# Reordering the tensor-engine tail for the last two batches, with the low-rank update split into halves

A Trainium2 kernel in raw Bass, reviewed for correctness before it was run.

## The reference

~~~python
import numpy as np
import jax
import jax.numpy as jnp
def _softmax(x, axis=-1):
    return jax.nn.softmax(x, axis=axis)
def _gelu(x):
    return jax.nn.gelu(x, approximate=True)
def _silu(x):
    return jax.nn.silu(x)
def _sigmoid(x):
    return jax.nn.sigmoid(x)
def _layernorm(x, axis=-1, eps=1e-05):
    m = jnp.mean(x, axis=axis, keepdims=True)
    v = jnp.var(x, axis=axis, keepdims=True)
    return (x - m) / jnp.sqrt(v + eps)
def _scatter_add(tgt, idx, src, axis=0):
    return tgt.at[idx].add(src)
def _segment_sum(src, seg, n):
    return jax.ops.segment_sum(src, seg, n)
kernel_name = 'mk_adaln_ffn_d1_seqx_r8_a91e5d'
def setup_inputs(seed: int=0):
    np.random.seed(seed)
    _w = jnp.asarray
    def _rec_inputs():
        import jax
        import jax.numpy as jnp
        _rk = jax.random.key(seed)
        x = -7.109e-05 + 0.9999 * jax.random.normal(jax.random.fold_in(_rk, 1), (8, 128, 512), jnp.float32)
        _lenS = 128 - jax.random.randint(jax.random.fold_in(_rk, 7), (8,), 0, max(1, 128 // 4) + 1, jnp.int32)
        _lenS2 = 128 - jax.random.randint(jax.random.fold_in(_rk, 8), (8,), 0, max(1, 128 // 4) + 1, jnp.int32)
        itok_B_1_14 = jax.random.randint(jax.random.fold_in(_rk, 11), (8,), 1, 15, jnp.int32)
        return (x, itok_B_1_14)
    x, itok_B_1_14 = _rec_inputs()
    def _L0_cond_setup():
        import jax, jax.numpy as jnp
        import numpy as np
        B, S, D_IN = (8, 256, 512)
        A, D_OUT = (16, 512)
        key = jax.random.key(seed)
        k1, k2, k3 = jax.random.split(key, 3)
        x = jax.random.normal(k1, (B, S, D_IN), dtype=jnp.float32)
        weight = jax.random.normal(k2, (A, D_OUT, D_IN), dtype=jnp.float32) * 0.02
        adapter_ids = jax.random.randint(k3, (B,), 0, A, dtype=jnp.int64)
        return {'x': x, 'weight': weight, 'adapter_ids': adapter_ids}
    _L0_cond_all = _L0_cond_setup()
    _L0_cond_in = {k: v for k, v in _L0_cond_all.items() if k in ('weight',)}
    del _L0_cond_all
    def _L0_ffn_setup():
        import jax, jax.numpy as jnp
        import numpy as np
        IMAGE_START_POS = 34
        Q_START = IMAGE_START_POS + 72 + 1
        Q_END = -1
        LORA_ALPHA = 32
        LORA_RANK = 16
        SCALING = LORA_ALPHA / LORA_RANK
        key = jax.random.key(seed)
        ks = jax.random.split(key, 7)
        B_, S, D, O, E, R = (4, 256, 512, 512, 8, LORA_RANK)
        s = 0.02
        return {'x': jax.random.normal(ks[0], (B_, S, D), jnp.float32), 'W': jax.random.normal(ks[1], (O, D), jnp.float32) * s, 'b': jax.random.normal(ks[2], (O,), jnp.float32) * s, 'A': jax.random.normal(ks[3], (E, R, D), jnp.float32) * s, 'B': jax.random.normal(ks[4], (E, O, R), jnp.float32) * s, 'router_W': jax.random.normal(ks[5], (E, D), jnp.float32) * s, 'router_b': jax.random.normal(ks[6], (E,), jnp.float32) * s}
    _L0_ffn_all = _L0_ffn_setup()
    _L0_ffn_in = {k: v for k, v in _L0_ffn_all.items() if k in ('W', 'b', 'A', 'B', 'router_W', 'router_b')}
    del _L0_ffn_all
    return {'x': x, 'itok_B_1_14': itok_B_1_14, 'L0_cond_weight': _L0_cond_in['weight'], 'L0_ffn_W': _L0_ffn_in['W'], 'L0_ffn_b': _L0_ffn_in['b'], 'L0_ffn_A': _L0_ffn_in['A'], 'L0_ffn_B': _L0_ffn_in['B'], 'L0_ffn_router_W': _L0_ffn_in['router_W'], 'L0_ffn_router_b': _L0_ffn_in['router_b']}
def reference(x, itok_B_1_14, L0_cond_weight, L0_ffn_W, L0_ffn_b, L0_ffn_A, L0_ffn_B, L0_ffn_router_W, L0_ffn_router_b):
    import jax
    import jax.numpy as jnp
    def _L0_cond_ref(x, weight, adapter_ids):
        import jax, jax.numpy as jnp
        import numpy as np
        B, S, D_IN = (8, 256, 512)
        A, D_OUT = (16, 512)
        w = weight[adapter_ids]
        return jnp.einsum('bij,bkj->bik', x, w)
    def _L0_ffn_ref(x, W, b, A, B, router_W, router_b):
        import jax, jax.numpy as jnp
        import numpy as np
        IMAGE_START_POS = 34
        Q_START = IMAGE_START_POS + 72 + 1
        Q_END = -1
        LORA_ALPHA = 32
        LORA_RANK = 16
        SCALING = LORA_ALPHA / LORA_RANK
        x_q = x[:, Q_START:Q_END, :]
        q = x_q.mean(axis=1)
        logits = q @ router_W.T + router_b
        routing = jax.nn.softmax(logits, axis=-1)
        base = x @ W.T + b
        t = jnp.einsum('bsd,erd->bser', x, A)
        lora = jnp.einsum('bser,eor,be->bso', t, B, routing) * SCALING
        return base + lora
    x = x + _L0_ffn_ref(_L0_cond_ref(x, L0_cond_weight, itok_B_1_14), L0_ffn_W, L0_ffn_b, L0_ffn_A, L0_ffn_B, L0_ffn_router_W, L0_ffn_router_b)
    return x
_drawn_inputs = setup_inputs
def setup_inputs(seed=0):
    import zlib
    import numpy as np
    out = dict(_drawn_inputs(seed))
    spreads = {}
    factors = {'L0_ffn_b': 2.909,
     'L0_ffn_A': 4.662,
     'L0_ffn_B': 4.658,
     'L0_ffn_router_W': 8.0,
     'L0_ffn_router_b': 8.0}
    for name, (base, spread) in spreads.items():
        noise = np.random.default_rng([zlib.crc32(name.encode()), seed]).standard_normal(out[name].shape)
        drawn = base * np.exp(spread * noise) if base else spread * noise
        out[name] = jnp.asarray(drawn.astype(out[name].dtype))
    for name, factor in factors.items():
        out[name] = (out[name] * factor).astype(out[name].dtype)
    return out
~~~

## The kernel before

This version passed the check below.

~~~python
from contextlib import ExitStack
import concourse.bass as bass
from concourse import mybir
P = 128
F32 = mybir.dt.float32
F32R = mybir.dt.float32r
BF16 = mybir.dt.bfloat16
ALU = mybir.AluOpType
ACT = mybir.ActivationFunctionType
Q_START, Q_END = 107, 127
LORA_SCALE = 2.0
def adapter_lora_kernel(nc, x, xT, ids, wcT, azwT, bT, bias, rbias, out):
    B, S, D = x.shape
    C = D // P
    NADAPT = wcT.shape[0]
    E = rbias.shape[1]
    ER = bT.shape[0]
    R = ER // E
    TZ = ER + E
    HALF = D // 2
    assert S == P and ER == P and C == 4 and B % 2 == 0 and B >= 8
    with ExitStack() as ctx:
        def sb(name, shape, dt=F32):
            return ctx.enter_context(nc.sbuf_tensor(name, shape, dt))
        def psum(name, banks=()):
            return ctx.enter_context(nc.psum_tensor(name, [P, *banks, D], F32))
        def sem(name):
            return ctx.enter_context(nc.semaphore(name))
        xT_raw = sb("xT_raw", [P, B, C, S])
        wc_raw = sb("wc_raw", [P, B, C, D])
        x_res = sb("x_res", [P, B, D])
        xT_hi = sb("xT_hi", [P, C, S], F32R)
        xT_lo = sb("xT_lo", [P, C, S], F32R)
        wc_hi = sb("wc_hi", [P, C, D], F32R)
        wc_lo = sb("wc_lo", [P, C, D], F32R)
        w_raw = sb("w_raw", [P, C, TZ + D])
        w_hi = sb("w_hi", [P, C, TZ + D], F32R)
        w_lo = sb("w_lo", [P, C, TZ + D], F32R)
        b_raw = sb("b_raw", [P, D])
        b_hi = sb("b_hi", [P, D], F32R)
        b_lo = sb("b_lo", [P, D], F32R)
        bias_bc = sb("bias_bc", [P, D])
        rbias_bc = sb("rbias_bc", [P, E])
        ident = sb("ident", [P, P])
        mean_w = sb("mean_w", [P, P])
        warm = sb("warm", [P, D], BF16)
        y_sb = sb("y_sb", [P, D])
        yT_hi = [sb(f"yT_hi{p}", [P, C, S], F32R) for p in range(2)]
        yT_lo = [sb(f"yT_lo{p}", [P, C, S], F32R) for p in range(2)]
        z_sb = sb("z_sb", [P, E])
        nlogit = sb("nlogit", [P, E])
        nmax = sb("nmax", [P, 1])
        expd = sb("expd", [P, E])
        esum = sb("esum", [P, 1])
        rsum = sb("rsum", [P, 1])
        ts = sb("ts", [P, ER])
        tsT_hi = sb("tsT_hi", [P, S], F32R)
        tsT_lo = sb("tsT_lo", [P, S], F32R)
        o_sb = [sb(f"o_sb{p}", [P, D]) for p in range(2)]
        ps_y = psum("ps_y")
        ps_yT = psum("ps_yT")
        ps_logit = psum("ps_logit")
        ps_tsT = psum("ps_tsT")
        ps_o = [psum(f"ps_o{p}", (2,)) for p in range(2)]
        BASE = slice(TZ, TZ + HALF)
        xT0_in = [sem(f"xT0_in{n}") for n in range(2)]
        wc0_in = [sem(f"wc0_in{c}") for c in range(C)]
        xT_in = [sem(f"xT_in{p}") for p in range(2)]
        wc_in = [[sem(f"wc_in{p}_{h}") for h in range(2)] for p in range(2)]
        x_in = [sem(f"x_in{p}") for p in range(2)]
        w_in = [sem(f"w_in{c}") for c in range(C)]
        b_in = sem("b_in")
        bias_in = sem("bias_in")
        rbias_in = sem("rbias_in")
        stored = [sem(f"stored{p}") for p in range(2)]
        last_stored = sem("last_stored")
        warm_ready = sem("warm_ready")
        ident_zeroed = sem("ident_zeroed")
        ident_ready = sem("ident_ready")
        mean_set = sem("mean_set")
        mean_ready = sem("mean_ready")
        w_hi_ready = sem("w_hi_ready")
        w_lo_ready = sem("w_lo_ready")
        b_hi_ready = sem("b_hi_ready")
        b_lo_ready = sem("b_lo_ready")
        y_done = sem("y_done")
        yT_done = sem("yT_done")
        tzb_done = sem("tzb_done")
        logit_done = sem("logit_done")
        tsT_done = sem("tsT_done")
        o_done = sem("o_done")
        xb_ready = sem("xb_ready")
        y_copied = sem("y_copied")
        yT_hi_ready = sem("yT_hi_ready")
        yT_lo_ready = sem("yT_lo_ready")
        z_copied = sem("z_copied")
        nlogit_ready = sem("nlogit_ready")
        nmax_ready = sem("nmax_ready")
        exp_ready = sem("exp_ready")
        rsum_ready = sem("rsum_ready")
        ts_ready = sem("ts_ready")
        tsT_hi_ready = sem("tsT_hi_ready")
        tsT_lo_ready = sem("tsT_lo_ready")
        o_ready = sem("o_ready")
        xT_hi_ready = sem("xT_hi_ready")
        xT_lo_ready = sem("xT_lo_ready")
        wc_hi_ready = sem("wc_hi_ready")
        wc_lo_ready = sem("wc_lo_ready")
        PAIRS = B // 2
        CH = C // 2
        SPLIT0 = 3
        WARM_UPS, WARM_COPY = 10, 4
        def flat(t):
            return t[:].rearrange("p c s -> p (c s)")
        def half(t, h):
            return t[:, CH * h:CH * (h + 1), :].rearrange("p c s -> p (c s)")
        def halves_split(b, h):
            return 2 * (b - SPLIT0) + h + 1
        def raw_half(b, h):
            return wc_raw[:, bass.ds(b, 1), CH * h:CH * (h + 1), :].rearrange("p b c o -> p (b c o)")
        def raw_x(b):
            return xT_raw[:, bass.ds(b, 1)].rearrange("p b c s -> p (b c s)")
        block = ctx.enter_context(nc.Block())
        @block.sync
        def _(sp):
            def adapter_of(b):
                return sp.value_load(ids[0:1, bass.ds(b, 1)], min_val=0, max_val=NADAPT - 1)
            def load_batch(k, slot, landed):
                b = 2 * k + slot
                a = adapter_of(b)
                if landed is not None:
                    sp.wait_ge(xT_in[slot], 16 * landed)
                    sp.wait_ge(wc_in[slot][0], 16 * landed)
                    sp.wait_ge(wc_in[slot][1], 16 * landed)
                sp.dma_start(raw_x(b), xT[bass.ds(b, 1)].rearrange("b p c s -> (b p) (c s)"))\
                    .then_inc(xT_in[slot], 16)
                for h in range(2):
                    sp.dma_start(raw_half(b, h),
                                 wcT[bass.ds(a, 1), :, CH * h:CH * (h + 1), :].rearrange("a p c o -> (a p) (c o)"))\
                        .then_inc(wc_in[slot][h], 16)
            def load_residual(k, slot):
                b = 2 * k + slot
                if not (isinstance(k, int) and k == 0):
                    sp.wait_ge(x_in[slot], 16 * k)
                sp.dma_start(x_res[:, bass.ds(b, 1)].rearrange("p b d -> p (b d)"),
                             x[bass.ds(b, 1)].rearrange("b s d -> (b s) d")).then_inc(x_in[slot], 16)
            def store(b, slot):
                sp.wait_ge(o_ready, b + 1)
                sp.dma_start(out[bass.ds(b, 1)].rearrange("b s d -> (b s) d"), o_sb[slot][:])\
                    .then_inc(stored[slot], 16)
            a = adapter_of(0)
            for c in range(C):
                if c < 2:
                    part = slice(0, 1) if c == 0 else slice(1, C)
                    sp.dma_start(xT_raw[:, 0, part, :], xT[0, :, part, :]).then_inc(xT0_in[c], 16)
                sp.dma_start(wc_raw[:, 0, c, :], wcT[bass.ds(a, 1), :, c, :].rearrange("a p o -> (a p) o"))\
                    .then_inc(wc0_in[c], 16)
            load_batch(0, 1, None)
            for c in range(C):
                sp.dma_start(w_raw[:, c, :], azwT[:, c, :]).then_inc(w_in[c], 16)
            sp.dma_start(rbias_bc[:], rbias.partition_broadcast(P)).then_inc(rbias_in, 16)
            load_batch(1, 0, None)
            sp.dma_start(b_raw[:], bT).then_inc(b_in, 16)
            load_batch(1, 1, 1)
            sp.dma_start(bias_bc[:], bias.partition_broadcast(P)).then_inc(bias_in, 16)
            load_residual(0, 0)
            load_residual(0, 1)
            with sp.Fori(2, PAIRS) as k:
                for slot in range(2):
                    load_batch(k, slot, k + slot - 1)
                    load_residual(k - 1, slot)
            for slot in range(2):
                load_residual(PAIRS - 1, slot)
            store(B - 3, 1)
            store(B - 2, 0)
            for n in range(2):
                sp.wait_ge(o_ready, B + n)
                sp.dma_start(out[B - 1, :, n * HALF:(n + 1) * HALF], o_sb[1][:, n * HALF:(n + 1) * HALF])\
                    .then_inc(stored[1] if n == 0 else last_stored, 16)
            for slot in range(2):
                sp.wait_ge(stored[slot], 16 * PAIRS)
            sp.wait_ge(last_stored, 16)
        @block.gpsimd
        def _(pool):
            nc.gpsimd.memset(ident[:], 0.0).then_inc(ident_zeroed, 1)
            nc.gpsimd.memset(mean_w[:], 1.0 / (Q_END - Q_START)).then_inc(mean_set, 1)
            pool.wait_ge(ident_zeroed, 1)
            nc.gpsimd.affine_select(out=ident[:], in_=ident[:], compare_op=ALU.not_equal, fill=1.0, base=0,
                                    pattern=[[-1, P]], channel_multiplier=1).then_inc(ident_ready, 1)
            pool.wait_ge(mean_set, 1)
            nc.gpsimd.affine_select(out=mean_w[:], in_=mean_w[:], compare_op=ALU.is_ge, fill=0.0, base=-Q_START,
                                    pattern=[[0, P]], channel_multiplier=1).then_inc(mean_set, 1)
            pool.wait_ge(mean_set, 2)
            nc.gpsimd.affine_select(out=mean_w[:], in_=mean_w[:], compare_op=ALU.is_ge, fill=0.0,
                                    base=Q_END - 1, pattern=[[0, P]],
                                    channel_multiplier=-1).then_inc(mean_ready, 1)
            def lo_x(b):
                pool.wait_ge(xT_hi_ready, b - SPLIT0 + 1)
                nc.gpsimd.tensor_tensor(flat(xT_lo), raw_x(b), flat(xT_hi).bitcast(F32), ALU.subtract)\
                    .then_inc(xT_lo_ready, 1)
            def add_bias(k, slot):
                pool.wait_ge(x_in[slot], 16 * (k + 1))
                pool.wait_ge(bias_in, 16)
                x_b = x_res[:, bass.ds(2 * k + slot, 1)].rearrange("p b d -> p (b d)")
                nc.gpsimd.tensor_tensor(x_b, x_b, bias_bc[:], ALU.add).then_inc(xb_ready, 1)
            with pool.Fori(0, PAIRS - 2) as k:
                for slot in range(2):
                    lo_x(2 * k + slot + SPLIT0)
                    add_bias(k, slot)
            lo_x(B - 1)
            for slot in range(2):
                add_bias(PAIRS - 2, slot)
            for slot in range(2):
                add_bias(PAIRS - 1, slot)
        @block.scalar
        def _(act):
            copy = nc.scalar.copy
            def hi_w(c):
                act.wait_ge(w_in[c], 16)
                copy(w_hi[:, c, :], w_raw[:, c, :]).then_inc(w_hi_ready, 1)
            def copy_y(b):
                act.wait_ge(y_done, b + 1)
                copy(y_sb[:], ps_y[:]).then_inc(y_copied, 1)
            def hi_yT(b, slot):
                act.wait_ge(yT_done, b + 1)
                copy(flat(yT_hi[slot]), ps_yT[:]).then_inc(yT_hi_ready, 1)
            def hi_x(k, slot):
                act.wait_ge(xT_in[slot], 16 * (k + slot))
                copy(flat(xT_hi), raw_x(2 * k + slot)).then_inc(xT_hi_ready, 1)
            def hi_wc(k, slot, h):
                act.wait_ge(wc_in[slot][h], 16 * (k + slot))
                copy(half(wc_hi, h), raw_half(2 * k + slot, h)).then_inc(wc_hi_ready, 1)
            def copy_z(b, bank):
                act.wait_ge(tzb_done, b + 1)
                copy(z_sb[:], bank[:, ER:TZ]).then_inc(z_copied, 1)
            def exponent(b):
                act.wait_ge(nmax_ready, b + 1)
                nc.scalar.activation(expd[:], nlogit[:], ACT.Exp, bias=nmax[:], scale=-1.0,
                                     accum_out=esum[:]).then_inc(exp_ready, 1)
            def hi_tsT(b):
                act.wait_ge(tsT_done, b + 1)
                copy(tsT_hi[:], ps_tsT[:, 0:S]).then_inc(tsT_hi_ready, 1)
            def store(b, slot):
                act.wait_ge(o_ready, b + 1)
                act.dma_start(out[bass.ds(b, 1)].rearrange("b s d -> (b s) d"), o_sb[slot][:])\
                    .then_inc(stored[slot], 16)
            def step(k, slot):
                b = 2 * k + slot
                hi_tsT(b - 1)
                copy_y(b + 1)
                hi_x(k + 1, slot)
                for h in range(2):
                    hi_wc(k + 1, slot, h)
                hi_yT(b + 1, 1 - slot)
                copy_z(b, ps_o[slot][:, 0])
                exponent(b)
                store(b - 1, 1 - slot)
            copy_y(0)
            hi_yT(0, 0)
            hi_w(0)
            hi_w(1)
            copy_y(1)
            hi_w(2)
            hi_w(3)
            hi_yT(1, 1)
            copy_z(0, ps_o[0][:, 0])
            exponent(0)
            act.wait_ge(b_in, 16)
            nc.scalar.mul(b_hi[:], b_raw[:], LORA_SCALE).then_inc(b_hi_ready, 1)
            with act.Fori(0, PAIRS - 2) as k:
                step(k, 1)
                step(k + 1, 0)
            step(PAIRS - 2, 1)
            hi_tsT(B - 3)
            copy_y(B - 1)
            hi_yT(B - 1, 1)
            copy_z(B - 2, ps_o[0][:, 0])
            exponent(B - 2)
            copy_z(B - 1, ps_y)
            hi_tsT(B - 2)
            exponent(B - 1)
            hi_tsT(B - 1)
        @block.vector
        def _(dve):
            tt = nc.vector.tensor_tensor
            def lo_w(c):
                dve.wait_ge(w_hi_ready, c + 1)
                tt(w_lo[:, c, :], w_raw[:, c, :], w_hi[:, c, :].bitcast(F32), ALU.subtract)\
                    .then_inc(w_lo_ready, 1)
            def lo_yT(b, slot):
                dve.wait_ge(yT_hi_ready, b + 1)
                tt(flat(yT_lo[slot]), ps_yT[:], flat(yT_hi[slot]).bitcast(F32), ALU.subtract)\
                    .then_inc(yT_lo_ready, 1)
            def lo_wc(b, h):
                dve.wait_ge(wc_hi_ready, halves_split(b, h))
                tt(half(wc_lo, h), raw_half(b, h), half(wc_hi, h).bitcast(F32), ALU.subtract)\
                    .then_inc(wc_lo_ready, 1)
            def negated_logits(b):
                dve.wait_ge(logit_done, b + 1)
                nc.vector.scalar_tensor_tensor(out=nlogit[:], in0=ps_logit[:, 0:E], scalar=-1.0, in1=rbias_bc[:],
                                               op0=ALU.mult, op1=ALU.subtract).then_inc(nlogit_ready, 1)
                dve.wait_ge(nlogit_ready, b + 1)
                nc.vector.tensor_reduce(nmax[:], nlogit[:], mybir.AxisListType.X, ALU.min).then_inc(nmax_ready, 1)
            def scale_t(b, bank):
                dve.wait_ge(exp_ready, b + 1)
                nc.vector.reciprocal(rsum[:], esum[:]).then_inc(rsum_ready, 1)
                dve.wait_ge(rsum_ready, b + 1)
                nc.vector.scalar_tensor_tensor(
                    out=ts[:].rearrange("p (e r) -> p e r", e=E),
                    in0=bank[:, 0:ER].rearrange("p (e r) -> p e r", e=E), scalar=rsum[:, 0:1],
                    in1=expd[:].unsqueeze(2).to_broadcast([P, E, R]), op0=ALU.mult,
                    op1=ALU.mult).then_inc(ts_ready, 1)
            def lo_tsT(b):
                dve.wait_ge(tsT_hi_ready, b + 1)
                tt(tsT_lo[:], ps_tsT[:, 0:S], tsT_hi[:].bitcast(F32), ALU.subtract).then_inc(tsT_lo_ready, 1)
            def add_residual(k, slot):
                b = 2 * k + slot
                dve.wait_ge(o_done, b + 1)
                dve.wait_ge(xb_ready, b + 1)
                if not (isinstance(k, int) and k == 0):
                    dve.wait_ge(stored[slot], 16 * k)
                tt(o_sb[slot][:].rearrange("p (n h) -> p n h", n=2), ps_o[slot][:, :, BASE],
                   x_res[:, bass.ds(b, 1)].rearrange("p b (n h) -> p (b n) h", n=2), ALU.add)\
                    .then_inc(o_ready, 1)
            def step(k, slot):
                b = 2 * k + slot
                lo_tsT(b - 1)
                lo_wc(b + 2, 0)
                lo_wc(b + 2, 1)
                add_residual(k - 1 + slot, 1 - slot)
                negated_logits(b)
                lo_yT(b + 1, 1 - slot)
                scale_t(b, ps_o[slot][:, 0])
            nc.vector.memset(warm[:], 0.0).then_inc(warm_ready, 1)
            lo_yT(0, 0)
            for c in range(C):
                lo_w(c)
            lo_yT(1, 1)
            dve.wait_ge(rbias_in, 16)
            negated_logits(0)
            scale_t(0, ps_o[0][:, 0])
            dve.wait_ge(b_hi_ready, 1)
            nc.vector.scalar_tensor_tensor(out=b_lo[:], in0=b_raw[:], scalar=LORA_SCALE, in1=b_hi[:].bitcast(F32),
                                           op0=ALU.mult, op1=ALU.subtract).then_inc(b_lo_ready, 1)
            step(0, 1)
            with dve.Fori(1, PAIRS - 1) as k:
                for slot in range(2):
                    step(k, slot)
            lo_tsT(B - 3)
            add_residual(PAIRS - 2, 1)
            lo_yT(B - 1, 1)
            negated_logits(B - 2)
            scale_t(B - 2, ps_o[0][:, 0])
            negated_logits(B - 1)
            lo_tsT(B - 2)
            scale_t(B - 1, ps_y)
            lo_tsT(B - 1)
            add_residual(PAIRS - 1, 0)
            dve.wait_ge(xb_ready, B)
            dve.wait_ge(stored[1], 16 * (PAIRS - 1))
            for n in range(2):
                dve.wait_ge(o_done, B + n)
                half_n = slice(n * HALF, (n + 1) * HALF)
                tt(o_sb[1][:, half_n], ps_o[1][:, n, BASE], x_res[:, B - 1, half_n], ALU.add).then_inc(o_ready, 1)
        @block.tensor
        def _(pe):
            mm = nc.tensor.matmul
            def keep_warm(n):
                for _ in range(n):
                    mm(ps_logit[:], warm[:, 0:P], warm[:], start=True, stop=True)
            def y_raw(b, c):
                last = mm(ps_y[:], xT_raw[:, b, c, :], wc_raw[:, b, c, :], start=(c == 0), stop=(c == C - 1))
                if c == C - 1:
                    last.then_inc(y_done, 1)
            def y_arrived(b, c):
                if c == 0:
                    pe.wait_ge(xT_in[b % 2], 16)
                if c % CH == 0:
                    pe.wait_ge(wc_in[b % 2][c // CH], 16)
            def y_split(b, c):
                if c == 0:
                    pe.wait_ge(xT_lo_ready, b - SPLIT0 + 1)
                if c % CH == 0:
                    pe.wait_ge(wc_lo_ready, halves_split(b, c // CH))
                mm(ps_y[:], xT_hi[:, c, :], wc_hi[:, c, :], start=(c == 0), stop=False)
                mm(ps_y[:], xT_hi[:, c, :], wc_lo[:, c, :], start=False, stop=False)
                last = mm(ps_y[:], xT_lo[:, c, :], wc_hi[:, c, :], start=False, stop=(c == C - 1))
                if c == C - 1:
                    last.then_inc(y_done, 1)
            def transpose_y(b):
                pe.wait_ge(y_copied, b + 1)
                for c in range(C):
                    last = nc.tensor.transpose(ps_yT[:, c * S:(c + 1) * S], y_sb[:, c * P:(c + 1) * P], ident[:])
                last.then_inc(yT_done, 1)
            FIRST = (slice(0, TZ + HALF), 0, slice(0, TZ + HALF))
            SECOND = (slice(TZ + HALF, TZ + D), 1, BASE)
            def products(b, slot, c, parts, banks):
                for stat, mov, n in ((yT_hi, w_hi, 0), (yT_hi, w_lo, 1), (yT_lo, w_hi, 2)):
                    for cols, bank, to in parts:
                        last = mm(banks[:, bank, to], stat[slot][:, c, :], mov[:, c, cols],
                                  start=(c == 0 and n == 0), stop=(c == C - 1 and n == 2))
                return last
            def wait_yT(b):
                pe.wait_ge(yT_hi_ready, b + 1)
                pe.wait_ge(yT_lo_ready, b + 1)
            def logits(b):
                pe.wait_ge(z_copied, b + 1)
                mm(ps_logit[:, 0:E], mean_w[:], z_sb[:], start=True, stop=True).then_inc(logit_done, 1)
            def transpose_t(b):
                pe.wait_ge(ts_ready, b + 1)
                nc.tensor.transpose(ps_tsT[:, 0:S], ts[:], ident[:]).then_inc(tsT_done, 1)
            def lora(b, slot, by_halves=False):
                pe.wait_ge(tsT_hi_ready, b + 1)
                pe.wait_ge(tsT_lo_ready, b + 1)
                for n in range(2):
                    for stat, mov in ((tsT_hi, b_hi), (tsT_hi, b_lo), (tsT_lo, b_hi)):
                        last = mm(ps_o[slot][:, n, BASE], stat[:], mov[:, n * HALF:(n + 1) * HALF], start=False,
                                  stop=False, skip_group_check=True)
                    if by_halves or n == 1:
                        last.then_inc(o_done, 1)
            def step(k, slot, y_ahead=True):
                b = 2 * k + slot
                wait_yT(b)
                if not (isinstance(k, int) and k == 0):
                    pe.wait_ge(o_ready, b - 1)
                products(b, slot, 0, (FIRST, SECOND), ps_o[slot])
                products(b, slot, 1, (FIRST, SECOND), ps_o[slot])
                transpose_y(b + 1)
                lora(b - 1, 1 - slot)
                products(b, slot, 2, (FIRST, SECOND), ps_o[slot])
                products(b, slot, 3, (FIRST, SECOND), ps_o[slot]).then_inc(tzb_done, 1)
                if y_ahead:
                    y_split(b + 2, 0)
                    logits(b)
                    for c in range(1, C):
                        y_split(b + 2, c)
                    transpose_t(b)
            pe.wait_ge(warm_ready, 1)
            keep_warm(WARM_UPS)
            for c in range(C):
                if c < 2:
                    pe.wait_ge(xT0_in[c], 16)
                pe.wait_ge(wc0_in[c], 16)
                y_raw(0, c)
            keep_warm(WARM_COPY)
            pe.wait_ge(ident_ready, 1)
            transpose_y(0)
            for c in range(C):
                y_arrived(1, c)
                y_raw(1, c)
            wait_yT(0)
            for c in range(C):
                pe.wait_ge(w_lo_ready, c + 1)
                last = products(0, 0, c, (FIRST, SECOND), ps_o[0])
                if c == 1:
                    transpose_y(1)
            last.then_inc(tzb_done, 1)
            for c in range(C):
                y_arrived(2, c)
                y_raw(2, c)
                if c == 0:
                    pe.wait_ge(mean_ready, 1)
                    logits(0)
            transpose_t(0)
            pe.wait_ge(b_hi_ready, 1)
            pe.wait_ge(b_lo_ready, 1)
            step(0, 1)
            with pe.Fori(1, PAIRS - 1) as k:
                for slot in range(2):
                    step(k, slot)
            step(PAIRS - 1, 0, y_ahead=False)
            last_slot = 1
            wait_yT(B - 1)
            for c in range(C):
                last = products(B - 1, last_slot, c, ((slice(0, TZ), 0, slice(0, TZ)),),
                                ps_y[:].unsqueeze(1))
            last.then_inc(tzb_done, 1)
            logits(B - 2)
            pe.wait_ge(o_ready, B - 2)
            base = ((slice(TZ, TZ + HALF), 0, BASE), SECOND)
            products(B - 1, last_slot, 0, base, ps_o[last_slot])
            logits(B - 1)
            products(B - 1, last_slot, 1, base, ps_o[last_slot])
            transpose_t(B - 2)
            products(B - 1, last_slot, 2, base, ps_o[last_slot])
            lora(B - 2, 0)
            transpose_t(B - 1)
            products(B - 1, last_slot, 3, base, ps_o[last_slot])
            lora(B - 1, last_slot, by_halves=True)
def kernel(x, itok_B_1_14, L0_cond_weight, L0_ffn_W, L0_ffn_b, L0_ffn_A, L0_ffn_B, L0_ffn_router_W,
           L0_ffn_router_b):
    import numpy as np
    import concourse.bacc as bacc
    from concourse.bass_utils import run_bass_kernel_spmd
    x, wc, w, bias, a, b, rw, rb = (np.asarray(v) for v in (
        x, L0_cond_weight, L0_ffn_W, L0_ffn_b, L0_ffn_A, L0_ffn_B, L0_ffn_router_W, L0_ffn_router_b))
    nb, s, d = x.shape
    c = d // P
    e, r, _ = a.shape
    def contraction_first(m):
        m = np.moveaxis(m.reshape(*m.shape[:-1], c, P), (-1, -2), (-3, -2))
        return np.ascontiguousarray(m)
    arrays = {
        "x": np.ascontiguousarray(x),
        "xT": contraction_first(x),
        "ids": np.ascontiguousarray(np.asarray(itok_B_1_14).reshape(1, nb)),
        "wcT": contraction_first(wc),
        "azwT": contraction_first(np.concatenate([a.reshape(e * r, d), rw, w])),
        "bT": np.ascontiguousarray(b.transpose(0, 2, 1).reshape(e * r, d)),
        "bias": np.ascontiguousarray(bias.reshape(1, d)),
        "rbias": np.ascontiguousarray(rb.reshape(1, e)),
    }
    nc = bacc.Bacc("TRN2", target_bir_lowering=False, num_devices=1)
    args = [nc.dram_tensor(f"in_{n}_dram", v.shape, mybir.dt.from_np(v.dtype), kind="ExternalInput").ap()
            for n, v in arrays.items()]
    out = nc.dram_tensor("out_0_dram", x.shape, F32, kind="ExternalOutput").ap()
    adapter_lora_kernel(nc, *args, out)
    got = run_bass_kernel_spmd(nc, [{f"in_{n}_dram": v for n, v in arrays.items()}], core_ids=[0])
    return got.results[0]["out_0_dram"]
~~~

## The change

The change reschedules the tensor engine's work after the main loop so that the softmax chains of the last two batches start earlier and hide behind base-projection matmuls. Batch B-2 computes its low-rank and router columns with the first output half (`FIRST`) and leaves `SECOND` for later, and `logits` and `transpose_t` are placed between independent products. `lora` is split into `lora_half`, so the first half of the last batch can be finished, added and stored while the second half is still being multiplied.

~~~diff
--- before.py
+++ after.py
@@ -408,18 +408,19 @@
                 mm(ps_logit[:, 0:E], mean_w[:], z_sb[:], start=True, stop=True).then_inc(logit_done, 1)
             def transpose_t(b):
                 pe.wait_ge(ts_ready, b + 1)
                 nc.tensor.transpose(ps_tsT[:, 0:S], ts[:], ident[:]).then_inc(tsT_done, 1)
-            def lora(b, slot, by_halves=False):
+            def lora_half(b, slot, n):
                 pe.wait_ge(tsT_hi_ready, b + 1)
                 pe.wait_ge(tsT_lo_ready, b + 1)
-                for n in range(2):
-                    for stat, mov in ((tsT_hi, b_hi), (tsT_hi, b_lo), (tsT_lo, b_hi)):
-                        last = mm(ps_o[slot][:, n, BASE], stat[:], mov[:, n * HALF:(n + 1) * HALF], start=False,
-                                  stop=False, skip_group_check=True)
-                    if by_halves or n == 1:
-                        last.then_inc(o_done, 1)
-            def step(k, slot, y_ahead=True):
+                for stat, mov in ((tsT_hi, b_hi), (tsT_hi, b_lo), (tsT_lo, b_hi)):
+                    last = mm(ps_o[slot][:, n, BASE], stat[:], mov[:, n * HALF:(n + 1) * HALF], start=False,
+                              stop=False, skip_group_check=True)
+                return last
+            def lora(b, slot):
+                lora_half(b, slot, 0)
+                lora_half(b, slot, 1).then_inc(o_done, 1)
+            def step(k, slot):
                 b = 2 * k + slot
                 wait_yT(b)
                 if not (isinstance(k, int) and k == 0):
                     pe.wait_ge(o_ready, b - 1)
@@ -428,14 +429,13 @@
                 transpose_y(b + 1)
                 lora(b - 1, 1 - slot)
                 products(b, slot, 2, (FIRST, SECOND), ps_o[slot])
                 products(b, slot, 3, (FIRST, SECOND), ps_o[slot]).then_inc(tzb_done, 1)
-                if y_ahead:
-                    y_split(b + 2, 0)
-                    logits(b)
-                    for c in range(1, C):
-                        y_split(b + 2, c)
-                    transpose_t(b)
+                y_split(b + 2, 0)
+                logits(b)
+                for c in range(1, C):
+                    y_split(b + 2, c)
+                transpose_t(b)
             pe.wait_ge(warm_ready, 1)
             keep_warm(WARM_UPS)
             for c in range(C):
                 if c < 2:
@@ -467,27 +467,39 @@
             step(0, 1)
             with pe.Fori(1, PAIRS - 1) as k:
                 for slot in range(2):
                     step(k, slot)
-            step(PAIRS - 1, 0, y_ahead=False)
-            last_slot = 1
+            b, slot = B - 2, 0
+            wait_yT(b)
+            pe.wait_ge(o_ready, b - 1)
+            for c in range(C):
+                if c == CH:
+                    transpose_y(b + 1)
+                    lora(b - 1, 1)
+                last = products(b, slot, c, (FIRST,), ps_o[slot])
+            last.then_inc(tzb_done, 1)
             wait_yT(B - 1)
             for c in range(C):
-                last = products(B - 1, last_slot, c, ((slice(0, TZ), 0, slice(0, TZ)),),
-                                ps_y[:].unsqueeze(1))
+                last = products(B - 1, 1, c, ((slice(0, TZ), 0, slice(0, TZ)),), ps_y[:].unsqueeze(1))
+                if c == CH - 1:
+                    logits(B - 2)
             last.then_inc(tzb_done, 1)
-            logits(B - 2)
+            for c in range(C):
+                products(B - 2, 0, c, (SECOND,), ps_o[0])
+                if c == CH:
+                    logits(B - 1)
+            transpose_t(B - 2)
             pe.wait_ge(o_ready, B - 2)
-            base = ((slice(TZ, TZ + HALF), 0, BASE), SECOND)
-            products(B - 1, last_slot, 0, base, ps_o[last_slot])
-            logits(B - 1)
-            products(B - 1, last_slot, 1, base, ps_o[last_slot])
-            transpose_t(B - 2)
-            products(B - 1, last_slot, 2, base, ps_o[last_slot])
+            for c in range(C):
+                products(B - 1, 1, c, ((slice(TZ, TZ + HALF), 0, BASE),), ps_o[1])
+            transpose_t(B - 1)
             lora(B - 2, 0)
-            transpose_t(B - 1)
-            products(B - 1, last_slot, 3, base, ps_o[last_slot])
-            lora(B - 1, last_slot, by_halves=True)
+            products(B - 1, 1, 0, (SECOND,), ps_o[1])
+            products(B - 1, 1, 1, (SECOND,), ps_o[1])
+            lora_half(B - 1, 1, 0).then_inc(o_done, 1)
+            products(B - 1, 1, 2, (SECOND,), ps_o[1])
+            products(B - 1, 1, 3, (SECOND,), ps_o[1])
+            lora_half(B - 1, 1, 1).then_inc(o_done, 1)
 def kernel(x, itok_B_1_14, L0_cond_weight, L0_ffn_W, L0_ffn_b, L0_ffn_A, L0_ffn_B, L0_ffn_router_W,
            L0_ffn_router_b):
     import numpy as np
     import concourse.bacc as bacc
~~~

## The check

The check is the build for the chip, then a run in the instruction-level simulator with its race detector on. The run must end, and the outputs must be finite and agree with the reference within bounds. The ways it can end:

A. it passes
B. a data race: two accesses to the same memory (SBUF, PSUM or DRAM) that nothing orders, a PSUM bank conflict among them
C. a semaphore race: a wait that different increments can meet, or an increment or clear that is not ordered with a wait and can change what the wait sees
D. deadlock or hang: instructions wait on each other for ever, whether the build finds the cycle, the simulator stops, or the run times out
E. NaN or inf turns up in an output or on the way
F. wrong values: finite, but they differ from the reference by more than the check allows
G. a read of memory that was never written or still holds another tile's data, or an access out of bounds
H. the build refuses the kernel: no space, an operand or instruction that the hardware rules do not allow, or a check of the builder such as low-precision accumulation
I. the chip stops the program with an error

## The review, before the run

Numbers used: B=8, PAIRS=4, C=4, CH=2, TZ=136, HALF=256. Only the PE program changed, so the ACT and DVE tails must still fit it.

**Counts and progress.** `tzb_done` reaches 7 after batch 6's `FIRST` products and 8 after batch 7's `ps_y` products. These match `copy_z(6)` and `copy_z(7)`. `o_done` goes 6 (`lora(5,1)`), 7 (`lora(6,0)`), then 8 and 9 from the halves. DVE waits for 6, 7, 8 and 9.

`logits(6)` needs `z_copied` 7, which needs only `tzb_done` 7. `logits(7)` needs `copy_z(7)`, which follows `exponent(6)`, which follows `logits(6)`. `transpose_t(6)` needs `scale_t(6)`, which precedes `negated_logits(7)` on DVE. No cycle found.

**ps_y.** Batch 7's products overwrite it after `transpose_y(7)` waited for `y_copied` 8. `copy_z(7)` and `scale_t(7)` read after `tzb_done` 8, and nothing writes it later. Safe.

**ps_o banks.** While DVE reads `ps_o[0][:, 0]` for batch 6, PE writes `SECOND` into bank 1. While DVE adds bank 0 of `ps_o[1]`, PE writes bank 1. The Trainium skill's PSUM page makes conflicts a matter of bank and quadrant, so separate banks are safe. Reuse of `ps_o[1]` is held by `pe.wait_ge(o_ready, B - 2)`. Each `start=True` precedes its bank's `lora_half`, so the accumulation is sound.

**ps_logit, z_sb, nlogit, expd, ts.** `copy_z(7)` follows `exponent(6)`, which waits on the `nmax_ready` that follows `logits(6)`. `exponent(7)` follows `hi_tsT(6)`, which waits for `transpose_t(6)`, hence for `scale_t(6)`. `scale_t(7)` follows `lo_tsT(6)`, hence `transpose_t(6)`. Safe.

**ps_tsT.** `transpose_t(7)` now comes before the waits inside `lora(6, 0)`. It still needs `ts_ready` 8, from `scale_t(7)`, which stands after `lo_tsT(6)` on the DVE queue. This relies on DVE order but is ordered.

**tsT_hi and tsT_lo: least trust.** Each is a single buffer: `tsT_hi = sb("tsT_hi", [P, S], F32R)`. The writer is ACT's `hi_tsT(b)`, guarded only by `act.wait_ge(tsT_done, b + 1)`. The reader on PE is `lora(b)`. Overwriting was safe because `lora(b - 1)` stood before `transpose_t(b)` in PE order, so `tsT_done` = b+1 also meant that the previous reader had finished. The loop's `step` keeps that order, and the old tail kept it too: `lora(B - 2, 0)` and then `transpose_t(B - 1)`.

The new tail issues `transpose_t(B - 1)` and then `lora(B - 2, 0)`. When `transpose_t(7)` completes, `tsT_done` becomes 8. ACT has already finished `exponent(7)`, since `ts_ready` 8 depends on it, so it is parked on exactly that value. It starts `copy(tsT_hi[:], ps_tsT[:, 0:S])`.

Meanwhile PE runs the six matmuls of `lora(6, 0)`, four of which read `tsT_hi`. Its waits are `tsT_hi_ready` and `tsT_lo_ready` at least 7, already true and no bar to the overwrite. `lo_tsT(7)` on DVE then writes `tsT_lo`, also unordered with the two matmuls that read it. The only signal from `lora(6, 0)` is `o_done` 7. ACT never waits on it, and DVE waits on it only after `lo_tsT(7)`.

So a PE read and an ACT write of the same SBUF bytes have no ordering path. In time they also fall together: both start as the transpose ends. If the late matmuls picked up batch 7's scores, batch 6 would be wrong too, but the race detector should stop the run before any comparison.

**Numerics, shapes, indices.** The same product terms are accumulated, and slices and destinations match the old tail. `ps_y[:].unsqueeze(1)` is unchanged. No new uninitialised read.

Chances: A 4%, B 89%, C 1%, D 1%, E 0.5%, F 3%, G 0.5%, H 1%, I 0%.

Forecast: B

## The result

The version failed with a data race.

~~~text
RaceCondition: Single-core race (core 0)
WRITE(tsT_hi) without proper synchronization with prior op READ(tsT_hi) which is PE instruction #367, but this WRITE is only synchronized with PE instructions through #362.
Prior Instruction I-1168 :  PE Matmult out=[dt.float32@ps_o0_set+648:[[1024, 128], [1, 256]]] in=[dt.float32r@b_lo_set+256:[[512, 128], [1, 256]], dt.float32r@tsT_hi_set:[[128, 128], [1, 128]]] start_tensor_calc=False stop_tensor_calc=False tile_size=(128, 128) tile_position=(0, 0) 
Current Instruction I-582 : ACT TensorCopy wait:S[tsT_done]>=8 out=[dt.float32r@tsT_hi_set:[[128, 128], [1, 128]]] in=[dt.float32@ps_tsT_set:[[512, 128], [1, 128]]]  update:S[tsT_hi_ready]++1
~~~

## The repair

A later version passed the same check. Against the failing version:

~~~diff
--- before.py
+++ after.py
@@ -490,9 +490,10 @@
             transpose_t(B - 2)
             pe.wait_ge(o_ready, B - 2)
             for c in range(C):
+                if c == C - 1:
+                    lora(B - 2, 0)
+                    transpose_t(B - 1)
                 products(B - 1, 1, c, ((slice(TZ, TZ + HALF), 0, BASE),), ps_o[1])
-            transpose_t(B - 1)
-            lora(B - 2, 0)
             products(B - 1, 1, 0, (SECOND,), ps_o[1])
             products(B - 1, 1, 1, (SECOND,), ps_o[1])
             lora_half(B - 1, 1, 0).then_inc(o_done, 1)
~~~

## Why

The fault is the order of two lines in the new tensor-engine tail, `transpose_t(B - 1)` followed by `lora(B - 2, 0)`. Together with the single buffer `tsT_hi = sb("tsT_hi", [P, S], F32R)`, that order leaves a read and a write of the same bytes unordered.

With B=8, `lora(B - 2, 0)` is batch 6 and reads batch 6's scores from `tsT_hi` and `tsT_lo`. `transpose_t(B - 1)` is batch 7, and its `.then_inc(tsT_done, 1)` brings `tsT_done` to 8. On ACT, `hi_tsT(B - 1)` runs `act.wait_ge(tsT_done, b + 1)` with b=7, so it waits for 8, then copies `ps_tsT[:, 0:S]` over `tsT_hi`. No other wait on ACT orders that copy behind the readers in `lora(6, 0)`.

In code order, PE issues the transpose, then the waits (the same two, once in each half) and six matmuls of `lora(6, 0)`. Once the transpose completes, ACT is free to write while PE may still be reading. The waits on `tsT_hi_ready` and `tsT_lo_ready` at 7 protect the matmuls only from reading too early, not from the buffer being replaced. The signal that ends those reads is `o_done`, which ACT never waits on.

The message fits this count. The current instruction is an ACT copy into `tsT_hi` with `wait:S[tsT_done]>=8`, which is `hi_tsT(7)`. The prior read writes `ps_o0_set+648`. 648 is 512 + 136, so it is bank 1 at `BASE`. Its other input is `b_lo_set+256`, the second half of `b_lo`.

So it is the `(tsT_hi, b_lo)` matmul with n=1, the fifth of the six in `lora(6, 0)` and the last to read `tsT_hi`. If the transpose is #362, each matmul takes one number and the waits take none, the fifth is #367, as printed. The numbering rule itself is not shown, but the distance of five agrees.

The old tail placed `lora(B - 2, 0)` before `transpose_t(B - 1)`, and the loop's `step` places `lora(b - 1, 1 - slot)` before `transpose_t(b)`. There, PE program order made `tsT_done` mean two things: the new transpose is in PSUM, and the previous reader has finished.

The repair adds `lora(B - 2, 0)` and then `transpose_t(B - 1)` inside the `for c in range(C)` loop, and deletes the reversed pair below it. The order of the two added lines is what removes the fault. `tsT_done` at 8 now comes from an instruction after every matmul of `lora(6, 0)`, so the ACT write is ordered behind the reads. That is a real ordering edge and not a silenced check, and the later version passed.

The same swap covers `tsT_lo`. The DVE write in `lo_tsT(7)` waits for `tsT_hi_ready` at 8, which comes after `hi_tsT(7)`. In the failing version that write was equally unordered with the two `tsT_lo` matmuls of `lora(6, 0)`. The run stopped at `tsT_hi`, so the tool never reported it.

The condition `if c == C - 1:` is not needed for the ordering. It puts the pair ahead of one more independent product, which gives PE work while ACT and DVE split batch 7's scores. Swapping the two original lines after the loop should give the same ordering; this is not run. The split into `lora_half`, the deferred `SECOND` products and the moved `logits` calls were kept and have nothing to do with the fault.

The evidence does not show whether the failing version's values would have been wrong, since the detector stopped the run first.

## On a chip

Harm is possible on a chip: by the Trainium skill's architecture page the engines run in parallel and synchronize only through semaphores, and no semaphore holds ACT's copy behind the late matmuls of `lora(6, 0)`. If a matmul read the overwritten `tsT_hi`, batch 6's output would take batch 7's scores in that product. Whether the timing really makes them overlap is not shown.

## The review in hindsight

The review was right in letter, buffer and instructions. The deciding step was to ask what the single buffer `tsT_hi` had been protected by, and to find that the protection was only program order on PE: "Overwriting was safe because `lora(b - 1)` stood before `transpose_t(b)` in PE order". It then compared that order in three places, the loop's `step`, the old tail and the new tail, and found it reversed in the last.

It also checked the candidate rescuers. The ready waits at 7 were already met, and `o_done` 7 had no waiter on ACT, and on DVE only after `lo_tsT(7)`. That closed the ways out and made the race certain from the code. The tool named the same write and, among the four `tsT_hi` reads the review counted, the last one.

One statement went further than the code supports: "In time they also fall together: both start as the transpose ends". No durations were worked out. The race did not depend on it, since the detector reports missing ordering.

The predicted `tsT_lo` race follows from the same reasoning, but no run shown reports it. The review's finding that `ps_tsT` is ordered through the DVE queue is not shown by a passing run either: the failing run reported no race on `ps_tsT` before it stopped, and the repair also puts `lora(6, 0)` and its waits ahead of `transpose_t(7)`.

## What to carry to other kernels

When instructions on one engine are reordered, list each single buffer whose reader sits on that engine and whose writer on another engine waits for a semaphore of a neighbouring instruction. Such a semaphore may carry a second meaning by position alone, namely that the old contents have been read, and moving its increment ahead of the reader drops that meaning without changing any count. A wait in the reader that the data is ready does nothing to stop the next overwrite. Compare the tail with the steady loop, since the loop often shows the order on which the buffer relies.
